# Attention phase: issuing the transposed row-maximum copies into the query operand from the GpSimd queue instead of the sync queue

A Trainium2 kernel in raw Bass, reviewed for correctness before it was run.

## The reference

~~~python
import numpy as np
import jax
import jax.numpy as jnp
def _softmax(x, axis=-1):
    return jax.nn.softmax(x, axis=axis)
def _gelu(x):
    return jax.nn.gelu(x, approximate=True)
def _silu(x):
    return jax.nn.silu(x)
def _sigmoid(x):
    return jax.nn.sigmoid(x)
def _layernorm(x, axis=-1, eps=1e-05):
    m = jnp.mean(x, axis=axis, keepdims=True)
    v = jnp.var(x, axis=axis, keepdims=True)
    return (x - m) / jnp.sqrt(v + eps)
def _scatter_add(tgt, idx, src, axis=0):
    return tgt.at[idx].add(src)
def _segment_sum(src, seg, n):
    return jax.ops.segment_sum(src, seg, n)
kernel_name = 'mk_macaron_d1_jaxref_r8_068b1b'
def setup_inputs(seed: int=0):
    np.random.seed(seed)
    _w = jnp.asarray
    def _L0_attn_setup():
        import jax, jax.numpy as jnp
        import numpy as np
        HEADS = 16
        PHI = (1.0 + np.sqrt(5.0)) / 2.0
        def phi_bias(L):
            pos = jnp.arange(L, dtype=jnp.float32) * PHI % 1.0
            dist = jnp.abs(pos[:, None] - pos[None, :])
            return jnp.log(jnp.exp(-dist) + 1e-08)
        key = jax.random.key(seed)
        k1, k2, k3, k4 = jax.random.split(key, 4)
        B, L, D = (2, 256, 128)
        x = jax.random.normal(k1, (B, L, D), dtype=jnp.float32)
        w_qkv = jax.random.normal(k2, (D, 3 * D), dtype=jnp.float32) * D ** (-0.5)
        w_proj = jax.random.normal(k3, (D, D), dtype=jnp.float32) * D ** (-0.5)
        b_proj = jax.random.normal(k4, (D,), dtype=jnp.float32) * 0.01
        return {'x': x, 'w_qkv': w_qkv, 'w_proj': w_proj, 'b_proj': b_proj}
    _L0_attn_in = _L0_attn_setup()
    def _L0_ffn_setup():
        import jax, jax.numpy as jnp
        import numpy as np
        DIM = 128
        HIDDEN = 512
        E = 8
        B, S = (2, 512)
        key = jax.random.key(seed)
        ks = jax.random.split(key, 8)
        sd = 1.0 / np.sqrt(DIM)
        sh = 1.0 / np.sqrt(HIDDEN)
        return {'x': jax.random.normal(ks[0], (B, S, DIM), dtype=jnp.float32), 'router_w': jax.random.uniform(ks[1], (DIM, E), jnp.float32, -sd, sd), 'router_b': jax.random.uniform(ks[2], (E,), jnp.float32, -sd, sd), 'w1': jax.random.uniform(ks[3], (E, DIM, 2 * HIDDEN), jnp.float32, -sd, sd), 'b1': jax.random.uniform(ks[4], (E, 2 * HIDDEN), jnp.float32, -sd, sd), 'w2': jax.random.uniform(ks[5], (E, HIDDEN, DIM), jnp.float32, -sh, sh), 'b2': jax.random.uniform(ks[6], (E, DIM), jnp.float32, -sh, sh)}
    _L0_ffn_in = _L0_ffn_setup()
    _d = {'L0_attn_x': _L0_attn_in['x'], 'L0_attn_w_qkv': _L0_attn_in['w_qkv'], 'L0_attn_w_proj': _L0_attn_in['w_proj'], 'L0_attn_b_proj': _L0_attn_in['b_proj'], 'L0_ffn_router_w': _L0_ffn_in['router_w'], 'L0_ffn_router_b': _L0_ffn_in['router_b'], 'L0_ffn_w1': _L0_ffn_in['w1'], 'L0_ffn_b1': _L0_ffn_in['b1'], 'L0_ffn_w2': _L0_ffn_in['w2'], 'L0_ffn_b2': _L0_ffn_in['b2']}
    _x0 = _d['L0_attn_x']
    _d['L0_attn_x'] = jax.random.normal(jax.random.fold_in(jax.random.key(seed), 1), (4, 1024, 128), dtype=_x0.dtype)
    del _x0
    return _d
def reference(L0_attn_x, L0_attn_w_qkv, L0_attn_w_proj, L0_attn_b_proj, L0_ffn_router_w, L0_ffn_router_b, L0_ffn_w1, L0_ffn_b1, L0_ffn_w2, L0_ffn_b2):
    def _L0_attn_ref(x, w_qkv, w_proj, b_proj):
        import jax, jax.numpy as jnp
        import numpy as np
        HEADS = 16
        PHI = (1.0 + np.sqrt(5.0)) / 2.0
        def phi_bias(L):
            pos = jnp.arange(L, dtype=jnp.float32) * PHI % 1.0
            dist = jnp.abs(pos[:, None] - pos[None, :])
            return jnp.log(jnp.exp(-dist) + 1e-08)
        B, L, D = x.shape
        H = HEADS
        Dh = D // H
        scale = Dh ** (-0.5)
        qkv = (x @ w_qkv).reshape(B, L, 3, H, Dh)
        q = jnp.transpose(qkv[:, :, 0], (0, 2, 1, 3))
        k = jnp.transpose(qkv[:, :, 1], (0, 2, 1, 3))
        v = jnp.transpose(qkv[:, :, 2], (0, 2, 1, 3))
        attn = jnp.einsum('bhid,bhjd->bhij', q, k) * scale
        attn = attn + phi_bias(L)[None, None]
        attn = jax.nn.softmax(attn, axis=-1)
        out = jnp.einsum('bhij,bhjd->bhid', attn, v)
        out = jnp.transpose(out, (0, 2, 1, 3)).reshape(B, L, D)
        return out @ w_proj + b_proj
    def _L0_ffn_ref(x, router_w, router_b, w1, b1, w2, b2):
        import jax, jax.numpy as jnp
        import numpy as np
        DIM = 128
        HIDDEN = 512
        E = 8
        B, S = (2, 512)
        logits = jnp.einsum('bsd,de->bse', x, router_w) + router_b
        probs = jax.nn.softmax(logits, axis=-1)
        top1 = jnp.argmax(probs, axis=-1)
        out = jnp.zeros_like(x)
        for i in range(E):
            h = jnp.einsum('bsd,df->bsf', x, w1[i]) + b1[i]
            a, g = jnp.split(h, 2, axis=-1)
            y = jnp.einsum('bsh,hd->bsd', a * jax.nn.sigmoid(g), w2[i]) + b2[i]
            out = out + jnp.where((top1 == i)[..., None], y, 0.0)
        return out
    x = L0_attn_x
    x = x + 0.5 * _L0_ffn_ref(_layernorm(x, axis=-1), L0_ffn_router_w, L0_ffn_router_b, L0_ffn_w1, L0_ffn_b1, L0_ffn_w2, L0_ffn_b2)
    x = x + _L0_attn_ref(_layernorm(x, axis=-1), L0_attn_w_qkv, L0_attn_w_proj, L0_attn_b_proj)
    x = x + 0.5 * _L0_ffn_ref(_layernorm(x, axis=-1), L0_ffn_router_w, L0_ffn_router_b, L0_ffn_w1, L0_ffn_b1, L0_ffn_w2, L0_ffn_b2)
    return x
_drawn_inputs = setup_inputs
def setup_inputs(seed=0):
    import zlib
    import numpy as np
    out = dict(_drawn_inputs(seed))
    spreads = {}
    factors = {'L0_attn_b_proj': 3.85, 'L0_ffn_b1': 3.219}
    for name, (base, spread) in spreads.items():
        noise = np.random.default_rng([zlib.crc32(name.encode()), seed]).standard_normal(out[name].shape)
        drawn = base * np.exp(spread * noise) if base else spread * noise
        out[name] = jnp.asarray(drawn.astype(out[name].dtype))
    for name, factor in factors.items():
        out[name] = (out[name] * factor).astype(out[name].dtype)
    return out
~~~

## The kernel before

This version passed the check below.

Parts that the change does not touch are left out, as marked.

~~~python
from contextlib import ExitStack
import concourse.bass as bass
from concourse import mybir
P = 128
D = 128
B, L = 4, 1024
NTOK = B * L
NT = NTOK // P
HEADS, DH = 16, 8
NHEAD = B * HEADS
E, HID = 8, 512
ET = NT + E - 1
REGION = NTOK + P
SPARE = E - 1
ROW = {"a": D + 1, "b": 2 * D + 1}
W1 = 2 * HID + 2 * HID // P
KT = L // P
HALF = 512
VW = DH + 1
COMBO = 9 * DH
BIAS0, BIASN = COMBO, 6 * KT
MAX0 = BIAS0 + BIASN
TROWS = MAX0 + 2
QSEQ, KSEQ = "hhhml", "hmlhm"
STORES = len(QSEQ) + len(KSEQ)
QPART = 2
SROWS = 4 * DH
ROWSIZE = DH * 2 * L
HEADSIZE = len(KSEQ) * ROWSIZE
PBLK = L + P
XBUF = 4
NBUF = 4
LN_EPS = 1e-5
ALU = mybir.AluOpType
ACT = mybir.ActivationFunctionType
AX = mybir.AxisListType
# ... lines 37 to 39 left out
C_ID, C_TRI, C_ONE, C_IOTA, C_BASE, C_CARRY, C_TOK, C_TILE = 0, 128, 256, 384, 392, 400, 440, 472
C_DIAG = C_TILE + ET
C_END = C_DIAG + KT * P
class Mem:
    def __init__(self, nc, ctx):
        self.nc, self.ctx = nc, ctx
    def sb(self, name, shape, dt=F32):
        return self.ctx.enter_context(self.nc.sbuf_tensor(name, shape, dt))
    def ps(self, name, shape, dt=F32):
        return self.ctx.enter_context(self.nc.psum_tensor(name, shape, dt))
    def sem(self, name):
        return self.ctx.enter_context(self.nc.semaphore(name))
def scatter_group(nc, pool, d, g, xn, n):
    row = ROW[g.turn]
    for t in range(4 * n, 4 * n + 4):
        pool.indirect_dma_start(
            out=d.sorted[g.turn], out_offset=bass.IndirectOffsetOnAxis(ap=g.pos[:, t:t + 1], axis=0),
            in_=xn[:, t * row:(t + 1) * row], in_offset=None).then_inc(g.s_put, 16)
# ... lines 58 to 107 left out
def phase_tokens(nc, d, g, tag):
    groups = NT // 4
    first, attend, last_part = tag == "first", tag == "attend", tag == "last"
    with ExitStack() as ctx:
# ... lines 112 to 124 left out
        row_len = D if attend else ROW[g.turn]
        xn_rows = sb("xn", [P, NT * row_len])
        xn = xn_rows[:].rearrange("p (t r) -> p t r", r=row_len)
        xt = xn[:, :, D + 1:] if last_part else g.x[:].rearrange("p (t d) -> p t d", d=D)
        s_src = [sem(f"src{n}") for n in range(groups)]
        if attend:
# ... lines 131 to 134 left out
            s_new, s_qk, s_v, s_hi, s_rest, s_mid, s_part = (
                sem(n) for n in ("new", "qk", "v", "hi", "rest", "mid", "part"))
            yb = sb("yb", [P, NT * D])
            s_out = g.s_out
        else:
            psL = banks("psL")
# ... lines 141 to 164 left out
        def _(sp):
# ... lines 166 to 193 left out
            if attend:
                load_results(sp, d, yb, s_src)
                for n in range(NBUF):
                    sp.dma_start(g.qop[n][BIAS0:MAX0, :], d.qbias).then_inc(g.s_init, 16)
                    sp.dma_start(g.kop[n][BIAS0:TROWS, :], d.kbias).then_inc(g.s_init, 16)
                for n in range(groups):
                    b, c = half(n)
                    for z, seq in enumerate((QSEQ, KSEQ)):
                        sp.wait_ge(s_part, 2 * n + z + 1)
                        for at, a in enumerate(seq):
                            sp.dma_start(d.qk[b * HEADS:(b + 1) * HEADS, at, :, z, c],
                                         part[:, n % 2, z, "hml".index(a), :]).then_inc(s_out[n % 2], 16)
                    if n == 1:
                        for s in range(2):
                            sp.wait_ge(s_out[s], 16 * STORES)
                    if n in (2, 3):
                        load_max_parts(sp, d, g, n - 2, n - 2)
# ... lines 211 to 216 left out
        @block.gpsimd
        def _(pool):
            def both_parities(n):
                b, c = half(n)
                pool.wait_ge(s_num_in[b], 64)
                nc.gpsimd.tensor_tensor(num[:, b % 2, 0, c], num[:, b % 2, 0, c], num[:, b % 2, 1, c],
                                        ALU.add).then_inc(s_num, 1)
            for t in range(-4, groups):
                if last_part and live(t + 4):
                    both_parities(t + 4)
                if attend and live(t + 4):
                    pool.wait_ge(s_src[t + 4], 16)
                    x = g.x[:, cols(t + 4)]
                    nc.gpsimd.tensor_tensor(x, yb[:, cols(t + 4)], x, ALU.add).then_inc(s_new, 1)
                if not attend and live(t):
                    pool.wait_ge(s_pos, t + 1)
                    scatter_group(nc, pool, d, g, xn_rows, t)
                if attend and live(t):
                    for z in range(2):
                        pool.wait_ge(s_mid, 2 * t + z + 1)
                        nc.gpsimd.tensor_tensor(part[:, t % 2, z, 2, :], rest[:, t % 2, z, :],
                                                part[:, t % 2, z, 1, :], ALU.subtract).then_inc(s_part, 1)
            if not attend:
                pool.wait_ge(g.s_put, 16 * NT)
        @block.vector
        def _(dve):
# ... lines 243 to 287 left out
            if not attend:
                nc.vector.tensor_copy(xn[:, :, D:D + 1], g.const[:, C_TOK:C_TOK + NT].unsqueeze(2))
            iota = g.const[:, C_IOTA:C_IOTA + E].unsqueeze(1).to_broadcast([P, 4, E])
            for t in range(-3, groups + 1):
# ... lines 292 to 437 left out
        def _(act):
            for t in range(-3, groups + 1):
# ... lines 440 to 446 left out
                if attend and live(n):
                    for z in range(2):
                        act.wait_ge(s_qk, 2 * n + z + 1)
                        if n >= 2 and z == 0:
                            act.wait_ge(s_out[s], 16 * STORES * (n // 2))
                        nc.scalar.activation(part[:, s, z, 0, :], psQ[z][s][:], ACT.Copy,
                                             scale=scale[z]).then_inc(s_hi, 1)
# ... lines 454 to 469 left out
def load_results(sp, d, to, s_got):
    y = d.y.rearrange("(p t) d -> p (t d)", p=P)
    for n in range(NT // 4):
        at = slice(n * HALF, (n + 1) * HALF)
        sp.dma_start(to[:, at], y[:, at]).then_inc(s_got[n], 16)
def phase_experts(nc, d, g, tag):
    row_len, to = ROW[tag], d.results[tag]
    with ExitStack() as ctx:
# ... lines 478 to 492 left out
        S = {n: m.sem(f"s_{n}{tag}") for n in
# ... lines 494 to 497 left out
        T = ET
        LOOPS = (T - 7) // XBUF
        AFTER = XBUF + XBUF * LOOPS
# ... lines 501 to 508 left out
        def live(at, lag):
            return at is None or 0 <= at - lag < T
        def later(at, lag, n):
            return at is None or at - lag >= n
        @block.sync
        def _(sp):
            def step(i, r, at, q):
                if live(at, -3):
                    if later(at, -3, XBUF):
                        sp.wait_ge(S["xt"], i)
                        sp.wait_ge(S["id"], i)
# ... lines 520 to 524 left out
        @block.gpsimd
        def _(pool):
            def step(i, r, at, q):
                if live(at, 1):
                    s = (r + 1) % 2
                    pool.wait_ge(S["y"], i)
                    pool.sem_inc(S["go"], 1)
                    pool.indirect_dma_start(
                        out=to, in_=y[:, s, :], in_offset=None,
                        bounds_check=NTOK - 1, oob_is_err=False,
                        out_offset=bass.IndirectOffsetOnAxis(
                            ap=ids[:, (r + 3) % XBUF:(r + 3) % XBUF + 1], axis=0)).then_inc(s_st[s], 16)
            steps(pool, step)
            for s in range(2):
                pool.wait_ge(s_st[s], 16 * ((T + 1 - s) // 2))
        @block.tensor
        def _(pe):
            pe.wait_ge(g.s_w, 48)
            def step(i, r, at, q):
                s = r % 2
                if live(at, 0):
                    pe.wait_ge(S["xsT"], i + 1)
                    pe.wait_ge(S["w1s"], i + 1)
                    for a, (ps, used) in enumerate(((psG[s], "sig"), (psA[s], "hid"))):
                        if later(at, 0, 2):
                            pe.wait_ge(S[used], i - 1)
                        for c in range(4):
# ... lines 552 to 555 left out
                if live(at, -1):
                    pe.wait_ge(s_xs[(r + 1) % XBUF], 16 * (q + (r + 1) // XBUF + 1))
                    if later(at, -1, 1):
                        pe.wait_ge(S["xsT"], i + 1)
                    nc.tensor.transpose(psX[:, 0:P], xs[:, (r + 1) % XBUF, 0:D], g.ident)\
                        .then_inc(S["xt"], 1)
                if live(at, 1):
                    e = pe.value_load(g.eid[0:1, bass.ds(i - 1, 1)], min_val=0, max_val=E - 1)
                    pe.wait_ge(S["hid"], i)
                    if later(at, 1, 2):
                        pe.wait_ge(S["y"], i - 2)
                    for c in range(4):
                        last = nc.tensor.matmul(psY[1 - s][:, 0:D], hid[:, 1 - s, c * P:(c + 1) * P],
                                                g.w2[:, bass.ds(e * HID + c * P, P)],
                                                start=(c == 0), stop=(c == 3))
                    last.then_inc(S["yp"], 1)
            steps(pe, step)
        @block.vector
        def _(dve):
            dve.wait_ge(g.s_w, 48)
            nc.vector.tensor_scalar(g.b2[:], g.b2[:], 0.5, None, ALU.mult)
            dve.drain()
            def expert(i):
                return dve.value_load(g.eid[0:1, bass.ds(i, 1)], min_val=0, max_val=E - 1)
            def step(i, r, at, q):
                s = r % 2
                if live(at, -1):
                    e = expert(i + 1)
                    if later(at, -1, 2):
                        dve.wait_ge(S["h"], 2 * i)
                        dve.wait_ge(S["hid"], i)
                    nc.vector.tensor_copy(w1s[:, 1 - s, :], g.w1[:, bass.ds(e * W1, W1)])\
                        .then_inc(S["w1s"], 1)
                    dve.wait_ge(s_xs[(r + 1) % XBUF], 16 * (q + (r + 1) // XBUF + 1))
                    if later(at, -1, XBUF):
                        dve.wait_ge(s_st[1 - s], 16 * (2 * q + (r - 3) // 2 + 1))
                    if tag == "b":
                        nc.vector.tensor_tensor(xb[:, (r + 1) % XBUF, :], g.b2[:, bass.ds(e * D, D)],
                                                xs[:, (r + 1) % XBUF, D + 1:], ALU.add)
                    nc.vector.tensor_copy(ids[:, (r + 1) % XBUF:(r + 1) % XBUF + 1],
                                          xs[:, (r + 1) % XBUF, D:D + 1]).then_inc(S["id"], 1)
                if live(at, 1):
                    if tag == "a":
                        e = expert(i - 1)
                        more = g.b2[:, bass.ds(e * D, D)]
                    else:
                        more = xb[:, (r + 3) % XBUF, :]
                        dve.drain()
                    dve.wait_ge(S["yp"], i)
                    if later(at, 1, 2):
                        dve.wait_ge(s_st[1 - s], 16 * (2 * q + (r - 3) // 2 + 1))
                    last = nc.vector.scalar_tensor_tensor(
                        out=y[:, 1 - s, :], in0=psY[1 - s][:, 0:D], scalar=0.5, in1=more,
                        op0=ALU.mult, op1=ALU.add)
                    last.then_inc(S["y"], 1)
                if live(at, 0):
                    if later(at, 0, 2):
                        dve.wait_ge(S["yp"], i - 1)
                    for c in range(4):
                        if c == 0:
                            dve.wait_ge(S["h"], 2 * i + 2)
                            dve.wait_ge(S["sig"], i + 1)
                        last = nc.vector.scalar_tensor_tensor(
                            out=hid[:, s, c * P:(c + 1) * P], in0=psA[s][:, c * P:(c + 1) * P],
                            scalar=w1s[:, s, 2 * HID + c:2 * HID + c + 1],
                            in1=sig[:, s, c * P:(c + 1) * P], op0=ALU.add, op1=ALU.mult)
                    last.then_inc(S["hid"], 1)
            steps(dve, step)
        @block.scalar
        def _(act):
            nc.scalar.activation(warm[:], g.const[0:1, 0:1], ACT.Sigmoid)
            def step(i, r, at, q):
                s = r % 2
                if live(at, 0):
                    act.wait_ge(S["h"], 2 * i + 1)
                    if later(at, 0, 2):
                        act.wait_ge(S["hid"], i - 1)
                    for c in range(4):
                        b = 2 * HID + 4 + c
                        last = nc.scalar.activation(sig[:, s, c * P:(c + 1) * P],
                                                    psG[s][:, c * P:(c + 1) * P], ACT.Sigmoid,
                                                    bias=w1s[:, s, b:b + 1])
                    last.then_inc(S["sig"], 1)
                if live(at, -1):
                    act.wait_ge(S["xt"], i + 2)
                    if later(at, -1, 2):
                        act.wait_ge(S["h"], 2 * i)
                    nc.scalar.copy(xsT[:, 1 - s, :], psX[:, 0:P]).then_inc(S["xsT"], 1)
            steps(act, step)
def load_sums(sp, d, g, b):
    sums = d.sums.rearrange("(b h) (j e) t -> b j h e t", h=HEADS, j=4)
    for j in range(4):
        a, half = j // 2, j % 2
        sp.dma_start(g.den[half * 64:half * 64 + 64, b % 2, a, :],
                     sums[b, j, :, DH, :].rearrange("h (j q) -> h j q", q=P)).then_inc(g.s_den_in[b], 16)
        sp.dma_start(g.num[:, b % 2, a, half * HALF:(half + 1) * HALF], sums[b, j, :, 0:DH, :])\
            .then_inc(g.s_num_in[b], 16)
def load_max_parts(sp, d, g, head, b):
    for u in range(4):
        q, k = u // 2 * HALF, L + u % 2 * HALF
        src = bass.AP(tensor=d.qk.tensor, offset=head * HEADSIZE + q,
                      ap=[[2 * L, SROWS], [k - q, 2], [1, HALF]])
        sp.dma_start(g.maxop[b][32 * u:32 * u + SROWS, :, :], src).then_inc(g.s_mop[b], 16)
def load_parts(sp, d, g, head, b):
    q = bass.AP(tensor=d.qk.tensor, offset=head * HEADSIZE + QPART * ROWSIZE,
                ap=[[2 * L, 3 * DH], [0, 3], [1, L]])
    k = bass.AP(tensor=d.qk.tensor, offset=head * HEADSIZE + L,
                ap=[[2 * L, 3 * DH], [ROWSIZE, 3], [1, L]])
    sp.dma_start(g.qop[b][0:COMBO, :], q).then_inc(g.s_op[b], 16)
    sp.dma_start(g.kop[b][0:COMBO, :], k).then_inc(g.s_op[b], 16)
def phase_attention(nc, d, g):
    with ExitStack() as ctx:
        m = Mem(nc, ctx)
        qop, kop, s_op, s_init = g.qop, g.kop, g.s_op, g.s_init
        maxop, s_mop = g.maxop, g.s_mop
        prob = [m.sb(f"prob{s}", [P, KT * PBLK]) for s in range(2)]
        vst = [m.sb(f"vst{s}", [P, KT, VW]) for s in range(2)]
        nmax = [m.sb(f"nmax{s}", [P, KT]) for s in range(2)]
        none = m.sb("none", [P, KT])
        mpart = [m.sb(f"mpart{s}", [P, 4, KT], BF16) for s in range(2)]
        mrow = [m.sb(f"mrow{s}", [P, 4 * KT], BF16) for s in range(2)]
        osum = [m.sb(f"osum{s}", [P, HALF]) for s in range(2)]
        psS = [m.ps(f"psS{s}", [P, 2, HALF]) for s in range(2)]
        psE = [m.ps(f"psE{s}", [P, HALF]) for s in range(3)]
        psV = m.ps("psV", [P, HALF])
        s_mr = [m.sem(f"s_mr{n}") for n in range(NBUF)]
        s_one = m.sem("s_one")
        s_s, s_max = m.sem("s_s"), m.sem("s_max")
        s_mp, s_mt = m.sem("s_mp"), m.sem("s_mt")
        s_t, s_exp = m.sem("s_t"), m.sem("s_exp")
        s_diag, s_vst = m.sem("s_diag"), m.sem("s_vst")
        s_pv, s_ev = m.sem("s_pv"), m.sem("s_ev")
        s_os = g.s_os
        block = ctx.enter_context(nc.Block())
        N = NHEAD
        ORDER = [0, 4, 1, 5, 2, 6, 3, 7]
        BANK = [n % 3 for n in range(16)]
        BANK_AGE = [min(a for a in range(1, 17) if BANK[(n - a) % 16] == BANK[n]) for n in range(16)]
        def steps(eng, step, lo, hi):
            for i in range(lo, NBUF):
                step(i, i, i, 0)
            with eng.Fori(0, N // NBUF - 2) as q:
                for k in range(NBUF, 2 * NBUF):
                    step(q * NBUF + k, k, None, q)
            for i in range(N - NBUF, hi):
                step(i, i, i, 0)
        def live(at, head):
            return at is None or 0 <= at + head < N
        def later(at, head, n):
            return at is None or at + head >= n
        def filled(q, r, head):
            return q + (r + head) // NBUF + 1
        @block.sync
        def _(sp):
            def step(i, r, at, q):
                if live(at, 2) and later(at, 0, 0):
                    if later(at, 2, NBUF):
                        sp.wait_ge(s_t, 16 * (i - 1))
                    load_parts(sp, d, g, i + 2, (r + 2) % NBUF)
                if live(at, -2):
                    sp.wait_ge(s_ev, i - 1)
                    sp.dma_start(d.sums[bass.ds(i - 2, 1), :, :].squeeze(),
                                 osum[r % 2][:]).then_inc(s_os[r % 2], 16)
                if live(at, 1):
                    b = (r + 1) % NBUF
                    sp.wait_ge(s_mt, i + 2)
                    for u in range(4):
                        sp.dma_start(qop[b][MAX0:TROWS, :].rearrange("a (t q) -> a t q", q=P)
                                     [:, :, 32 * u:32 * u + 32],
                                     mrow[(r + 1) % 2][32 * u:32 * u + 2 * KT, :]).then_inc(s_mr[b], 16)
                if live(at, 4) and later(at, 0, 0):
                    sp.wait_ge(s_s, 8 * (i + 1))
                    load_max_parts(sp, d, g, i + 4, r % NBUF)
                if at == N - 3:
                    for s in range(2):
                        sp.wait_ge(s_os[s], 16 * (N // 2 - 3 + s))
                    sp.dma_start(g.pickhead[:], d.pickhead).then_inc(g.s_pick, 16)
                    for batch in range(2):
                        load_sums(sp, d, g, batch)
            for s in range(2):
                sp.wait_ge(g.s_out[s], 16 * STORES * (NT // 8))
            steps(sp, step, -3, N + 2)
        @block.tensor
        def _(pe):
            pe.wait_ge(s_init, 16 * 2 * NBUF)
            pe.wait_ge(s_one, 5)
            def step(i, r, at, q):
                def weigh(kt):
                    b = r % NBUF
                    for half in range(2):
                        n = 2 * kt + half
                        if n == 0:
                            pe.wait_ge(s_op[b], 32 * filled(q, r, 0))
                            pe.wait_ge(s_mr[b], 64 * filled(q, r, 0))
                        if later(at, 0, 1) or n >= BANK_AGE[n]:
                            pe.wait_ge(s_exp, 16 * i + n + 1 - BANK_AGE[n])
                        nc.tensor.matmul(psE[BANK[n]][:], kop[b][0:TROWS, kt * P:(kt + 1) * P],
                                         qop[b][0:TROWS, half * HALF:(half + 1) * HALF],
                                         start=True, stop=True).then_inc(s_t, 1)
                def score(n):
                    b, qt, u = (r + 2) % NBUF, ORDER[n], 2 * (n % 2)
                    if n == 0:
                        pe.wait_ge(s_mop[b], 64 * filled(q, r, 2))
                    if later(at, 2, 1) or n >= 2:
                        pe.wait_ge(s_max, 8 * (i + 2) + n - 1)
                    for half in range(2):
                        lo = 32 * (u + half)
                        last = nc.tensor.matmul(psS[n % 2][:, half, :],
                                                maxop[b][lo:lo + SROWS, 0, qt % 4 * P:(qt % 4 + 1) * P],
                                                maxop[b][lo:lo + SROWS, 1, :], start=True, stop=True)
                    last.then_inc(s_s, 1)
                def gather(p):
                    if p == 0:
                        pe.wait_ge(s_vst, i)
                        if later(at, -1, 1):
                            pe.wait_ge(s_ev, i - 1)
                    if p in (0, 2):
                        pe.wait_ge(s_diag, 2 * i - 1 + p // 2)
                        pe.wait_ge(s_exp, 16 * i - 8 + 8 * (p // 2))
                    for j in range(4):
                        k, half = 2 * p + j // 2, j % 2
                        last = nc.tensor.matmul(
                            psV[32 * j:32 * j + VW, :], vst[(r + 1) % 2][:, k, :],
                            prob[(r + 1) % 2][:, k * PBLK + half * HALF:k * PBLK + (half + 1) * HALF],
                            start=(p == 0), stop=(p == 3))
                    if p == 3:
                        last.then_inc(s_pv, 1)
                for p in range(4):
                    if live(at, 0):
                        weigh(2 * p)
                    if live(at, 2):
                        score(2 * p)
                        score(2 * p + 1)
                    if live(at, 0):
                        weigh(2 * p + 1)
                    if live(at, -1):
                        gather(p)
            steps(pe, step, -2, N + 1)
        @block.vector
        def _(dve):
            nc.vector.memset(psV[:], 0.0).then_inc(s_one, 1)
            for s in range(2):
                nc.vector.memset(vst[s][:, :, DH:VW], 1.0).then_inc(s_one, 1)
            for s in range(2):
                nc.vector.memset(mpart[s][:, 2:4, :], 0.0).then_inc(s_one, 1)
            def step(i, r, at, q):
                for n in range(KT):
                    if n == 2 and live(at, 1):
                        dve.wait_ge(s_mp, i + 2)
                        if later(at, 1, 2):
                            dve.wait_ge(s_mr[(r + 3) % NBUF], 64 * filled(q, r, -1))
                        nc.vector.transpose(mrow[(r + 1) % 2][:],
                                            mpart[(r + 1) % 2][:].rearrange("p a t -> p (a t)"))\
                            .then_inc(s_mt, 1)
                    if live(at, 2):
                        qt = ORDER[n]
                        dve.wait_ge(s_s, 8 * (i + 2) + n + 1)
                        if n == 0 and later(at, 2, 2):
                            dve.wait_ge(s_mp, i + 1)
                        nc.vector.tensor_reduce(nmax[r % 2][:, qt:qt + 1], psS[n % 2][:], AX.XY, ALU.max,
                                                negate=True).then_inc(s_max, 1)
            steps(dve, step, -2, 63)
        @block.scalar
        def _(act):
            def step(i, r, at, q):
                for n in range(16):
                    if live(at, 0):
                        act.wait_ge(s_t, 16 * i + n + 1)
                        if n == 0 and later(at, 0, 2):
                            act.wait_ge(s_pv, i - 1)
                        kt, half = n // 2, n % 2
                        lo = kt * PBLK + half * HALF
                        nc.scalar.activation(prob[r % 2][:, lo:lo + HALF], psE[BANK[n]][:],
                                             ACT.Exp).then_inc(s_exp, 1)
                    if n == 0 and live(at, -2):
                        act.wait_ge(s_pv, i - 1)
                        if later(at, -2, 2):
                            act.wait_ge(s_os[r % 2], 16 * (2 * q + r // 2 - 1))
                        nc.scalar.copy(osum[r % 2][:], psV[:]).then_inc(s_ev, 1)
            steps(act, step, -1, 66)
        @block.gpsimd
        def _(pool):
            pool.wait_ge(s_one, 5)
            nc.gpsimd.memset(none[:], 0.0)
            x = g.x[:].rearrange("p (t d) -> p t d", d=D)
            nc.gpsimd.tensor_tensor(x, x, g.bproj[:].unsqueeze(1).to_broadcast([P, NT, D]), ALU.add)
            pool.drain()
            diag = g.const[:, C_DIAG:C_DIAG + KT * P].rearrange("p (k q) -> p k q", q=P)
            def step(i, r, at, q):
                if live(at, 1):
                    mp, nm = mpart[(r + 1) % 2], nmax[(r + 1) % 2]
                    pool.wait_ge(s_max, 8 * (i + 2))
                    if later(at, 1, 2):
                        pool.wait_ge(s_mt, i)
                    if later(at, 0, 2):
                        pool.wait_ge(s_pv, i - 1)
                    nc.gpsimd.tensor_tensor(mp[:, 0, :], nm[:], none[:], ALU.add)
                    pool.drain()
                    nc.gpsimd.tensor_tensor(mp[:, 1, :], nm[:], mp[:, 0, :], ALU.subtract).then_inc(s_mp, 1)
                if live(at, 0):
                    if not live(at, 1):
                        pool.wait_ge(s_pv, i - 1)
                    nc.gpsimd.tensor_copy(
                        vst[r % 2][:, :, 0:DH].unsqueeze(1),
                        g.v[:, bass.ds(i, 1), :, :]).then_inc(s_vst, 1)
                    for h in range(2):
                        pool.wait_ge(s_exp, 16 * i + 8 * (h + 1))
                        dst = diag_blocks(prob[r % 2], h)
                        nc.gpsimd.tensor_tensor(dst, dst, diag[:, 4 * h:4 * h + 4, :],
                                                ALU.mult).then_inc(s_diag, 1)
            def diag_blocks(pr, h):
                full = pr[:, 0:P]
                return bass.AP(tensor=full.tensor, offset=4 * h * (PBLK + P),
                               ap=[list(full.ap[0]), [PBLK + P, 4], [1, P]])
            steps(pool, step, -1, 64)
class Names:
    pass
def build(nc, ins, out):
    d, g = Names(), Names()
    d.x, d.w_qkv, d.w_proj, d.b_proj, d.router_w, d.router_b = ins[0:6]
    d.w1, d.w2, d.b2, d.const, d.padding, d.pickhead, d.qbias, d.kbias = ins[6:14]
    d.sorted = {turn: nc.dram_tensor(f"sorted_{turn}", (E * REGION + SPARE * P, ROW[turn]), F32,
                                     kind="Internal").ap() for turn in "ab"}
    d.y = nc.dram_tensor("results", (NTOK, D), F32, kind="Internal").ap()
    d.results = {"a": d.y, "b": out}
    d.sums = nc.dram_tensor("weighted_sums", (NHEAD, P, HALF), F32, kind="Internal").ap()
    d.qk = nc.dram_tensor("qk_parts", (NHEAD, len(KSEQ), DH, 2, L), BF16, kind="Internal").ap()
    with ExitStack() as ctx:
        m = Mem(nc, ctx)
        g.x = m.sb("x", [P, NT * D])
        g.const = m.sb("const", [P, C_END])
        g.ident = g.const[:, C_ID:C_ID + P]
        g.wr = m.sb("wr", [P, E])
        g.br = m.sb("br", [P, E])
        g.wqkv = m.sb("wqkv", [P, 3 * D])
        g.wproj = m.sb("wproj", [P, D])
        g.bproj = m.sb("bproj", [P, D])
        g.s_spare, g.s_later = m.sem("s_spare"), m.sem("s_later")
        g.pos = m.sb("pos", [P, NT], I32)
        g.eid = m.sb("eid", [1, ET], I32)
        g.trow = m.sb("trow", [1, ET], I32)
        def experts_memory(tag, ectx):
            em = Mem(nc, ectx)
            g.w1, g.w2 = em.sb(f"w1{tag}", [P, E * W1]), em.sb(f"w2{tag}", [P, E * HID])
            g.b2 = em.sb(f"b2{tag}", [P, E * D])
            g.s_w = em.sem(f"s_w{tag}")
            g.s_put = em.sem(f"s_put{tag}")
            g.turn = tag
        with ExitStack() as ectx:
            experts_memory("a", ectx)
            phase_tokens(nc, d, g, "first")
            phase_experts(nc, d, g, "a")
        g.num, g.den = m.sb("num", [P, 2, 2, L]), m.sb("den", [P, 2, 2, P])
        g.pickhead = m.sb("pickhead", [P, KT * P])
        g.s_num_in = [m.sem(f"s_num_in{b}") for b in range(B)]
        g.s_den_in = [m.sem(f"s_den_in{b}") for b in range(B)]
        g.s_os = [m.sem(f"s_os{s}") for s in range(2)]
        g.s_pick = m.sem("s_pick")
        with ExitStack() as actx:
            am = Mem(nc, actx)
            g.v = am.sb("v", [P, NHEAD, KT, DH])
            g.qop = [am.sb(f"qop{n}", [TROWS, L], BF16) for n in range(NBUF)]
            g.kop = [am.sb(f"kop{n}", [TROWS, L], BF16) for n in range(NBUF)]
            g.maxop = [am.sb(f"maxop{n}", [P, 2, HALF], BF16) for n in range(NBUF)]
            g.s_mop = [am.sem(f"s_mop{n}") for n in range(NBUF)]
            g.s_op = [am.sem(f"s_op{n}") for n in range(NBUF)]
            g.s_init = am.sem("s_init")
            g.s_out = [am.sem(f"s_out{s}") for s in range(2)]
            phase_tokens(nc, d, g, "attend")
            phase_attention(nc, d, g)
        with ExitStack() as ectx:
            experts_memory("b", ectx)
            phase_tokens(nc, d, g, "last")
            phase_experts(nc, d, g, "b")
def kernel(L0_attn_x, L0_attn_w_qkv, L0_attn_w_proj, L0_attn_b_proj, L0_ffn_router_w, L0_ffn_router_b,
           L0_ffn_w1, L0_ffn_b1, L0_ffn_w2, L0_ffn_b2):
    import numpy as np
    import ml_dtypes
    import concourse.bacc as bacc
    from concourse.bass_utils import run_bass_kernel_spmd
    bf16 = ml_dtypes.bfloat16
    phi = np.float32((1.0 + np.sqrt(5.0)) / 2.0)
    pos = (np.arange(L, dtype=np.float32) * phi) % np.float32(1.0)
    order = np.argsort(pos, kind="stable")
    p = pos[order]
    def parts(a):
        hi = a.astype(bf16)
        mid = (a - hi.astype(np.float32)).astype(bf16)
        lo = (a - hi.astype(np.float32) - mid.astype(np.float32)).astype(bf16)
        return hi, mid, lo
    tile = np.arange(L) // P
    qbias = np.zeros((6, KT, L), bf16)
    kbias = np.zeros((6 * KT + 2, L), bf16)
    for t in range(KT):
        sign = np.where(tile <= t, np.float32(1), np.float32(-1))
        for a, part in enumerate(parts(p)):
            qbias[a, t] = (sign * part.astype(np.float32)).astype(bf16)
            qbias[3 + a, t] = (-sign).astype(bf16)
            kbias[a * KT + t] = (tile == t).astype(bf16)
            kbias[(3 + a) * KT + t] = np.where(tile == t, part.astype(np.float32), np.float32(0)).astype(bf16)
    kbias[6 * KT:] = np.ones((2, L), bf16)
    const = np.zeros((P, C_END), np.float32)
    const[:, C_ID:C_ID + P] = np.eye(P)
    const[:, C_TRI:C_TRI + P] = np.triu(np.ones((P, P)), 1)
    const[:, C_ONE:C_ONE + P] = 1.0
    pickhead = np.zeros((2, HEADS, KT // 2, KT, HEADS, DH), np.float32)
    for h in range(HEADS):
        for k in range(KT):
            pickhead[k // (KT // 2), h, k % (KT // 2), k, h] = 1.0
    padding = np.zeros(((E + SPARE) * P, ROW["b"]), np.float32)
    padding[:, D] = NTOK + np.arange((E + SPARE) * P)
    for t in range(KT):
        pt = p[t * P:(t + 1) * P].astype(np.float64)
        const[:, C_DIAG + t * P:C_DIAG + (t + 1) * P] = np.exp(-2.0 * np.maximum(0.0, pt[None, :] - pt[:, None]))
    const[:, C_IOTA:C_IOTA + E] = np.arange(E) - E
    const[0, C_BASE:C_BASE + E] = np.arange(E) * REGION
    const[:, C_CARRY:C_CARRY + 5 * E] = np.tile([0.0, 1.0, 1.0, 1.0, 1.0], E)
    const[:, C_TOK:C_TOK + NT] = np.arange(P)[:, None] * NT + np.arange(NT)
    const[:, C_TILE:C_TILE + ET] = np.arange(ET) * P
    def tiled(a):
        return np.ascontiguousarray(a.reshape(NT, P, D).transpose(1, 0, 2)).reshape(P, NT * D)
    arrays = {
        "x": tiled(np.asarray(L0_attn_x)[:, order, :]),
# ... lines 979 to 986 left out
        "b2": np.asarray(L0_ffn_b2).reshape(E * D),
        "const": const, "padding": padding, "pickhead": pickhead.reshape(P, KT * P),
        "qbias": qbias.reshape(6 * KT, L), "kbias": kbias,
    }
    arrays = {f"in_{n}": np.ascontiguousarray(a) for n, a in arrays.items()}
    nc = bacc.Bacc("TRN2", target_bir_lowering=False, num_devices=1)
    ins = [nc.dram_tensor(n, a.shape, mybir.dt.from_np(a.dtype), kind="ExternalInput").ap()
           for n, a in arrays.items()]
    out = nc.dram_tensor("out_x", (NTOK, D), F32, kind="ExternalOutput").ap()
    build(nc, ins, out)
    r = run_bass_kernel_spmd(nc, [arrays], core_ids=[0])
    y = np.asarray(r.results[0]["out_x"]).reshape(P, NT, D).transpose(1, 0, 2).reshape(B, L, D)
    back = np.empty_like(order)
    back[order] = np.arange(L)
    return y[:, back, :]
~~~

## The change

The four small copies per head that carry the transposed negated row maxima from `mrow` into rows `MAX0:TROWS` of `qop` move from the sync engine's program to GpSimd's. The sync queue is then left with the operand loads, the maximum-operand loads, the result stores and, near the end, the loads of `pickhead` and of the sums, so a late transpose no longer holds those up. GpSimd issues the copies between the `vst` copy and the diagonal correction. It waits for the transpose and for the last matmuls that read the buffer, and it takes its own start-up waits on `s_init` and `g.s_out`.

~~~diff
--- before.py
+++ after.py
@@ -678,9 +678,9 @@
         psS = [m.ps(f"psS{s}", [P, 2, HALF]) for s in range(2)]
         psE = [m.ps(f"psE{s}", [P, HALF]) for s in range(3)]
         psV = m.ps("psV", [P, HALF])
         s_mr = [m.sem(f"s_mr{n}") for n in range(NBUF)]
-        s_one = m.sem("s_one")
+        s_one, s_go = m.sem("s_one"), m.sem("s_go")
         s_s, s_max = m.sem("s_s"), m.sem("s_max")
         s_mp, s_mt = m.sem("s_mp"), m.sem("s_mt")
         s_t, s_exp = m.sem("s_t"), m.sem("s_exp")
         s_diag, s_vst = m.sem("s_diag"), m.sem("s_vst")
@@ -715,15 +715,8 @@
                 if live(at, -2):
                     sp.wait_ge(s_ev, i - 1)
                     sp.dma_start(d.sums[bass.ds(i - 2, 1), :, :].squeeze(),
                                  osum[r % 2][:]).then_inc(s_os[r % 2], 16)
-                if live(at, 1):
-                    b = (r + 1) % NBUF
-                    sp.wait_ge(s_mt, i + 2)
-                    for u in range(4):
-                        sp.dma_start(qop[b][MAX0:TROWS, :].rearrange("a (t q) -> a t q", q=P)
-                                     [:, :, 32 * u:32 * u + 32],
-                                     mrow[(r + 1) % 2][32 * u:32 * u + 2 * KT, :]).then_inc(s_mr[b], 16)
                 if live(at, 4) and later(at, 0, 0):
                     sp.wait_ge(s_s, 8 * (i + 1))
                     load_max_parts(sp, d, g, i + 4, r % NBUF)
                 if at == N - 3:
@@ -835,8 +828,11 @@
             steps(act, step, -1, 66)
         @block.gpsimd
         def _(pool):
             pool.wait_ge(s_one, 5)
+            pool.wait_ge(s_init, 16 * 2 * NBUF)
+            for s in range(2):
+                pool.wait_ge(g.s_out[s], 16 * STORES * (NT // 8))
             nc.gpsimd.memset(none[:], 0.0)
             x = g.x[:].rearrange("p (t d) -> p t d", d=D)
             nc.gpsimd.tensor_tensor(x, x, g.bproj[:].unsqueeze(1).to_broadcast([P, NT, D]), ALU.add)
             pool.drain()
@@ -857,8 +853,19 @@
                         pool.wait_ge(s_pv, i - 1)
                     nc.gpsimd.tensor_copy(
                         vst[r % 2][:, :, 0:DH].unsqueeze(1),
                         g.v[:, bass.ds(i, 1), :, :]).then_inc(s_vst, 1)
+                if live(at, 1):
+                    if later(at, 1, NBUF):
+                        pool.wait_ge(s_t, 16 * (i - 2))
+                    b = (r + 1) % NBUF
+                    pool.wait_ge(s_mt, i + 2)
+                    pool.sem_inc(s_go, 1)
+                    for u in range(4):
+                        pool.dma_start(qop[b][MAX0:TROWS, :].rearrange("a (t q) -> a t q", q=P)
+                                     [:, :, 32 * u:32 * u + 32],
+                                     mrow[(r + 1) % 2][32 * u:32 * u + 2 * KT, :]).then_inc(s_mr[b], 16)
+                if live(at, 0):
                     for h in range(2):
                         pool.wait_ge(s_exp, 16 * i + 8 * (h + 1))
                         dst = diag_blocks(prob[r % 2], h)
                         nc.gpsimd.tensor_tensor(dst, dst, diag[:, 4 * h:4 * h + 4, :],
~~~

## The check

The check is the build for the chip, then a run in the instruction-level simulator with its race detector on. The run must end, and the outputs must be finite and agree with the reference within bounds. The ways it can end:

A. it passes
B. a data race: two accesses to the same memory (SBUF, PSUM or DRAM) that nothing orders, a PSUM bank conflict among them
C. a semaphore race: a wait that different increments can meet, or an increment or clear that is not ordered with a wait and can change what the wait sees
D. deadlock or hang: instructions wait on each other for ever, whether the build finds the cycle, the simulator stops, or the run times out
E. NaN or inf turns up in an output or on the way
F. wrong values: finite, but they differ from the reference by more than the check allows
G. a read of memory that was never written or still holds another tile's data, or an access out of bounds
H. the build refuses the kernel: no space, an operand or instruction that the hardware rules do not allow, or a check of the builder such as low-precision accumulation
I. the chip stops the program with an error

## The review, before the run

The riskiest point is a wait cycle, because GpSimd now blocks on `s_mt` before its diagonal work.

**Deadlock.**
- GpSimd step i first raises `s_mp` to i+2. It then waits `s_mt >= i + 2`, and only afterwards multiplies the diagonal of head i.
- `s_mt` = i+2 comes from DVE step i at n == 2. DVE needs `s_mp >= i+2`, already raised, and the `s_mr` of head i-1, issued in GpSimd step i-2.
- DVE's first two reductions need PE's `score(0)` and `score(1)` of head i+2. In PE step i only `weigh(0)` of head i precedes them.
- `weigh(0)` needs the `s_mr` of head i from GpSimd step i-1, and `s_exp >= 16*i` (`BANK_AGE[0]` is 1). Those are head i-1's exponentials, fed by PE step i-1.
- `gather(0)` comes after those scores, and the only diagonal it needs is head i-1's, from GpSimd step i-1. Nothing on this path needs the diagonal of head i, so there is no cycle.
- Sync does not close one either. Head i's parts are loaded in sync step i-2, which waits `s_t` 16*(i-3).

**Ends of the loops.**
- Sync's old copies ran for at = -1..62. GpSimd runs `steps(pool, step, -1, 64)` with `live(at, 1)`, which is also -1..62, so 64 heads get four copies each.
- At i = -1 the wait is `s_mt >= 1`, which DVE step -1 supplies after GpSimd's `s_mp`. At i = 62 the wait is 64, which DVE's last step supplies.

**Reuse of `qop[b]` rows 120 and 121.**
- Head i+1 overwrites head i-3. On sync this was covered one step earlier by `load_parts`, which waited 16*(i-2).
- The new `pool.wait_ge(s_t, 16 * (i - 2))` restores it: heads 0..i-3 are finished. `later(at, 1, NBUF)` starts it at i = 3 with 16, which is head 0 complete.
- Rows 0..71 (`load_parts`) and 72..119 (`qbias`) are other partitions with their own semaphores.

**Reuse of `mrow`.** DVE waits `s_mr[(r + 3) % NBUF]` at `64 * filled(q, r, -1)`, which is head i-1, the previous user of that half. All four copies must have landed.

**Semaphore counts.**
- `s_mr[b]` gets 4 × 16 = 64 per head, and PE waits `64 * filled(q, r, 0)`. Increments for the next head in that buffer follow the `s_t` and `s_mt` waits, which follow both PE's and DVE's waits on the old value.
- `s_init` has 8 DMAs, 128. Each `g.s_out` has 4 groups × 10 stores × 16 = 640. Both targets are exact, and all those DMAs were issued in the preceding phase.
- `s_go` is only incremented, like `S["go"]` in the experts phase.

**What sync loses.** Its remaining DMAs keep their own guards: `s_t` for `qop`/`kop`, `s_s` for `maxop`, `s_ev` for `osum`, `s_os` for the sums. None relied on the removed `s_mt` wait.

**End of the phase.** PE's `s_mr` waits cover every GpSimd copy, including head 63, before the buffers are released.

**Shapes and queue rules.**
- The source is 16 partitions × 32 and the destination 2 × 8 × 32, so 512 elements each. Partition a*8+t matches the transposed column order. These are the same patterns as before.
- The destination's partition step is in dim 0. Both sides are bf16, there is no cast, and neither is in PSUM.
- The Trainium skill's DMA page ("DMA: Bandwidth & Descriptors") allows plain copies from GpSimd. It warns that VectorE's 2-port modes can delay descriptor generation, which costs time and not correctness.

**Numerics.** The same bytes reach the same places.

**Least trusted place.** The middle of GpSimd's step deserves the least trust, where `s_mt` for head i+1 is awaited ahead of head i's diagonal. The trace above closes it. A smaller doubt is a builder or simulator rule for plain software-generated copies with unequal dimensions.

Chances: A 0.86, B 0.04, C 0.02, D 0.04, E 0.005, F 0.01, G 0.01, H 0.01, I 0.005.

Forecast: A

## The result

The version passed the check. It also gave the right result on a Trainium2 chip.

## An earlier try

An earlier version of this change failed with a data race:

~~~text
RaceCondition: Single-core race (core 0)
WRITE(prob0) without proper synchronization with prior op READ(part_attend) that updates s_out0 to 528, but this WRITE only waited on s_out0 >= 480. The prior op is SDMA packets on HWDGE queue of SP (qSPDynamicHW) engines 0,1,2,3,4,5,6,7,8,9,10,11,12,13,14,15 (#155 on engine 0).
Prior Instruction I-2576 :  SP DMACopy out=[dt.bfloat16@qk_parts_set+3964928:[[81920, 16], [2048, 8], [1, 512]]] in=[dt.bfloat16@part_attend_set:[[6144, 128], [1, 1], [1, 512]]] queue=qSPDynamicHW mode=Copy oob_is_err=True cce_op=AluOpType.bypass single_packet=False ant_dge_precooked=False  update:S[s_out0]+=16
Current Instruction I-4968 : ACT Activation wait:S[s_t]>=10 out=[dt.float32@prob0_set+5120:[[9216, 128], [1, 512]]] in=[dt.float32@psE0_set:[[512, 128], [1, 512]], 0, 1, 0] func=ActivationFunctionType.Exp  update:S[s_exp]++1
~~~

From that version to this one:

~~~diff
--- before.py
+++ after.py
@@ -673,19 +673,19 @@
         nmax = [m.sb(f"nmax{s}", [P, KT]) for s in range(2)]
         none = m.sb("none", [P, KT])
         mpart = [m.sb(f"mpart{s}", [P, 4, KT], BF16) for s in range(2)]
         mrow = [m.sb(f"mrow{s}", [P, 4 * KT], BF16) for s in range(2)]
         osum = [m.sb(f"osum{s}", [P, HALF]) for s in range(2)]
         psS = [m.ps(f"psS{s}", [P, 2, HALF]) for s in range(2)]
         psE = [m.ps(f"psE{s}", [P, HALF]) for s in range(3)]
         psV = m.ps("psV", [P, HALF])
         s_mr = [m.sem(f"s_mr{n}") for n in range(NBUF)]
-        s_one = m.sem("s_one")
+        s_one, s_go = m.sem("s_one"), m.sem("s_go")
         s_s, s_max = m.sem("s_s"), m.sem("s_max")
         s_mp, s_mt = m.sem("s_mp"), m.sem("s_mt")
         s_t, s_exp = m.sem("s_t"), m.sem("s_exp")
         s_diag, s_vst = m.sem("s_diag"), m.sem("s_vst")
         s_pv, s_ev = m.sem("s_pv"), m.sem("s_ev")
         s_os = g.s_os
         block = ctx.enter_context(nc.Block())
         N = NHEAD
         ORDER = [0, 4, 1, 5, 2, 6, 3, 7]
@@ -823,18 +823,21 @@
                     if n == 0 and live(at, -2):
                         act.wait_ge(s_pv, i - 1)
                         if later(at, -2, 2):
                             act.wait_ge(s_os[r % 2], 16 * (2 * q + r // 2 - 1))
                         nc.scalar.copy(osum[r % 2][:], psV[:]).then_inc(s_ev, 1)
             steps(act, step, -1, 66)
         @block.gpsimd
         def _(pool):
             pool.wait_ge(s_one, 5)
+            pool.wait_ge(s_init, 16 * 2 * NBUF)
+            for s in range(2):
+                pool.wait_ge(g.s_out[s], 16 * STORES * (NT // 8))
             nc.gpsimd.memset(none[:], 0.0)
             x = g.x[:].rearrange("p (t d) -> p t d", d=D)
             nc.gpsimd.tensor_tensor(x, x, g.bproj[:].unsqueeze(1).to_broadcast([P, NT, D]), ALU.add)
             pool.drain()
             diag = g.const[:, C_DIAG:C_DIAG + KT * P].rearrange("p (k q) -> p k q", q=P)
             def step(i, r, at, q):
                 if live(at, 1):
                     mp, nm = mpart[(r + 1) % 2], nmax[(r + 1) % 2]
                     pool.wait_ge(s_max, 8 * (i + 2))
@@ -850,18 +853,19 @@
                         pool.wait_ge(s_pv, i - 1)
                     nc.gpsimd.tensor_copy(
                         vst[r % 2][:, :, 0:DH].unsqueeze(1),
                         g.v[:, bass.ds(i, 1), :, :]).then_inc(s_vst, 1)
                 if live(at, 1):
                     if later(at, 1, NBUF):
                         pool.wait_ge(s_t, 16 * (i - 2))
                     b = (r + 1) % NBUF
                     pool.wait_ge(s_mt, i + 2)
+                    pool.sem_inc(s_go, 1)
                     for u in range(4):
                         pool.dma_start(qop[b][MAX0:TROWS, :].rearrange("a (t q) -> a t q", q=P)
                                      [:, :, 32 * u:32 * u + 32],
                                      mrow[(r + 1) % 2][32 * u:32 * u + 2 * KT, :]).then_inc(s_mr[b], 16)
                 if live(at, 0):
                     for h in range(2):
                         pool.wait_ge(s_exp, 16 * i + 8 * (h + 1))
                         dst = diag_blocks(prob[r % 2], h)
                         nc.gpsimd.tensor_tensor(dst, dst, diag[:, 4 * h:4 * h + 4, :],
~~~

## Which parts matter

Each of these was run through the same check:

- the change without its part at lines 719 to 725 (from `if live(at, 1):`) of the kernel before: failed with a data race ("RaceCondition: Single-core race (core 0) / WRITE(qop0) without proper synchronization with prior op WRITE(qop0) that updates s_mr0 to 16, but this WRITE only waited on s_mr0 >= 0. Both are SDMA packets (numbered per (queue, engine) ring, over the whole run, in the order their producers registered them): prior is packets on HWDGE queue of SP (qSPDynamicHW) engines 0,1 (#179 on engine 0); current is packets on SWDGE queue 0 (qPoolDynamic) engines 0,1 (#71 on engine 0): different DMA queues, and nothing but a waited semaphore orders packets across queues. R")
- the change without its part at lines 861 to 861 (from `for h in range(2):`) of the kernel before: deadlocked ("DeadlockException: Deadlock detected! / simulate(): machine quiescent with 23 timeline(s) still parked — deadlock: /   core 0 I-3161: parked on SemWait { wait: SyncWait { sync_type: semaphore, id: 196, ant_name: Some("s_t"), wait_mode: sem_ge_imm, wait_value: Some(16), wait_reg: None }, receive_overhead_ns: 0 }")

## Why

**The wait on `g.s_out`.** This is the place an earlier try decides. The attention tensors take over SBUF that the token phase used, and that phase's stores out of `part` may still be in flight. Sync waits for them before its steps: `sp.wait_ge(g.s_out[s], 16 * STORES * (NT // 8))`, which is 16 × 10 × 4 = 640.

In the kernel before, the row-maximum copies passed that fact on. Sync issued them after the wait, PE's `weigh(0)` of head 0 waited for `s_mr[0]`, and ACT waited for `s_t`. The shown `load_parts` on sync starts at step 0 with head 2, so the parts of heads 0 and 1 are not loaded after that wait by any shown line.

Moving the copies to GpSimd cut the chain. The earlier try failed exactly there. `s_t` >= 10 and offset 5120 = 4 × 1152 + 512 make the racing write the exponential n = 9 of head 0. The read raises `s_out0` to 528 = 480 + 3 × 16, the third store of group 6. ACT knew only 480, which equals the token phase's `16 * STORES * (n // 2)` at n = 6. The final version has GpSimd wait for 640 before any copy, so `s_mr`, `s_t` and ACT's write follow it again.

**One issuer for the copies.** With sync's seven lines kept beside GpSimd's new ones, the detector reports two unordered writes of `qop0`, the prior one raising `s_mr0` to 16. The tool says that nothing but a waited semaphore orders packets across queues.

With GpSimd's copies left out and sync's removed, nothing raises `s_mr`. Sync's step 2 stands at `sp.wait_ge(s_t, 16 * (i - 1))`, value 16. PE's step 0 stands earlier, at `pe.wait_ge(s_mr[b], 64 * filled(q, r, 0))`, so no `weigh` matmul raises `s_t`. The tool shows the wait on 16 but names no engine; ACT would stop at 1, so sync is the reading that fits.

**Place inside the GpSimd step.** The copies wait for `s_mt >= i + 2`. DVE's transpose for that value waits for `s_mp >= i + 2`, which GpSimd raises earlier in the same step. The two scores DVE needs first come after PE's `weigh(0)` of head i, whose copies GpSimd issued in step i-1. Had the block stood above the `s_mp` increment, GpSimd and DVE would wait on each other (not run).

**Reuse of `qop` and `mrow`.** Head i+1 overwrites head i-3's rows, and `pool.wait_ge(s_t, 16 * (i - 2))` covers heads 0 to i-3. It is not the only guard: GpSimd's step i-1 ended on `s_exp` at 16 × i, which follows those matmuls. DVE waits for `s_mr` of head i-1 before it rewrites that half of `mrow`.

**Not settled.** The three waits (one on `s_init`, two on `g.s_out`) and `pool.sem_inc(s_go, 1)` were added in one step. The message names `s_out`, so its wait is the cure it asks for. Whether the `s_init` wait, the `s_go` increment or the new `s_t` wait is needed was not run.

## On a chip

The result given here says the version was also right on a Trainium2 chip. Open is the gain in time, for which nothing is shown: the Trainium skill's SBUF page says descriptors for DMAs issued from GpSimd are written by GpSimd itself and can be held up while VectorE holds the shared port pair, a matter of delay.

## The review in hindsight

The forecast was right. The step that decided it was the wait trace around GpSimd's `s_mt`, ending in "so there is no cycle", together with the finding that 64 heads get four copies each. The run without the inserted copies agrees with the second: PE's first `weigh` depends on them.

There is a real gap. Under "What sync loses" the review says "None relied on the removed `s_mt` wait". That asks only about the DMAs that stayed on sync. It does not ask which engines learned of sync's `g.s_out` wait through the DMAs that left.

The new `g.s_out` waits were checked only for whether they can be met: "Both targets are exact", with all the DMAs issued in the preceding phase. The reason to ask for them could be read from the code: `load_parts` on sync runs only when `later(at, 0, 0)` holds, so for head 0 `s_mr` was the shown link from sync's wait through PE to ACT's first writes of `prob`. The earlier try failed on that link, and no line of the review traces it.

## What to carry to other kernels

When a DMA moves to another engine's queue, list every wait the old engine had passed before issuing it, and every engine that learned of those waits through the DMA's semaphore. A start-up wait that guards reused memory can reach a distant writer through such a copy, as `g.s_out` reached ACT here, so the wait has to reach that writer again, for instance by the new issuer or that writer taking it over, unless another link still carries it. Remove the old issue in the same change, because two queues writing the same bytes are ordered only by a waited semaphore.
